# A change to a kernel

A Trainium2 kernel in raw Bass. Each change is traced through the code before it is run; then its result is given, and at the end why.

## The inputs

The reference program's inputs, by name, type and shape:

~~~text
L0_attn_x: float32 [4, 1024, 256]
L0_attn_Wq: float32 [256, 256]
L0_attn_bq: float32 [256]
L0_attn_Wk: float32 [256, 256]
L0_attn_bk: float32 [256]
L0_attn_Wv: float32 [256, 256]
L0_attn_bv: float32 [256]
L0_attn_Wo: float32 [256, 256]
L0_attn_bo: float32 [256]
L0_ffn_wf: float32 [256, 256]
L0_ffn_uf: float32 [256, 256]
L0_ffn_bf: float32 [256]
L0_ffn_wi: float32 [256, 256]
L0_ffn_ui: float32 [256, 256]
L0_ffn_bi: float32 [256]
L0_ffn_wc: float32 [256, 256]
L0_ffn_uc: float32 [256, 256]
L0_ffn_bc: float32 [256]
L0_ffn_wo: float32 [256, 256]
L0_ffn_uo: float32 [256, 256]
L0_ffn_bo: float32 [256]
L0_ffn_in_c: float32 [256]
L0_c: float32 [4, 256]
L0_wmod: float32 [256, 1536]
~~~

## The kernel

This version passes the check below. Parts that the changes do not touch are left out, as marked.

~~~python
from contextlib import ExitStack
import concourse.bass as bass
from concourse import mybir
F32 = mybir.dt.float32
BF16 = mybir.dt.bfloat16
F32R = mybir.dt.float32r
ALU = mybir.AluOpType
ACT = mybir.ActivationFunctionType
AX = mybir.AxisListType
P = 128
BATCH, L, D = 4, 1024, 256
HEADS = 16
DK = D // HEADS
DT = D // P
TT = L // P
HALF = L // 2
GROUPS = HEADS // 2
KT = L // P
STEPS = GROUPS * KT
LEAD = 13
BANKS = 3
RING = 4
STACK = 3 * DK
ROWS = STACK + 3
TILE = 64
VW = DK + 1
# ... lines 27 to 29 left out
GATES = 3
GATE_RING = 4
WQ, WK, WV, WO, WF, WI, WC, WX, UF, UI, UC = range(11)
BQ, BK, BF, BI, BC, C0 = range(6)
BV, BO, BH = range(3)
SA, CA, SB, CB = range(4)
MOD_COLS = (0, 1, 3, 4)
GA, GB = 2, 5
PRODUCTS = ((0, 0), (0, 1), (1, 0))
PIECES = 2
BLOCKS = [(n, h, qk, product[qk]) for n, product in enumerate(PRODUCTS) for h in range(2) for qk in range(2)]
T_ORDER = ((0, 0), (1, 0), (0, 1), (1, 1))
S_ORDER = ((0, 0), (1, 0), (1, 1), (0, 1))
NORM2_STATS = range(20, 24)
# ... lines 44 to 49 stand in the diff
    return [2 * k, 2 * k + 1]
V_CHUNKS = ((0, 4), (5, 5), (6, 6), (7, 7))
# ... lines 52 to 54 left out
BY_ACT = ("maxT", "oT", "hT", "h2T", "qk", "gate", "mod_rows")
class Phase:
# ... lines 57 to 59 left out
    def __init__(self, b, base, split_base, qkv, post, plan=None):
        self.b, self.base, self.split_base, self.qkv, self.post = b, base, split_base, qkv, post
        self.by_turns = plan is not None
        self.plan = self.of_steps() if plan is None else plan
# ... lines 64 to 72 left out
        self.features = [(name, k) for _, name, k in self.plan if name in FEATURES]
        self.at = {step: (name, k) for step, name, k in self.plan}
    def of_steps(self):
        free = [i for i in range(STEPS) if i % KT not in (2, 4)]
        dense = [(n, k) for n, ks in self.POST + self.QKV + self.FFN for k in ks]
        of_next = [n for n, _ in self.QKV]
        plan = []
# ... lines 80 to 85 stand in the diff
            if self.qkv or hp < GROUPS - 1:
                plan.append((hp * KT + 4, "maxT", hp))
        return sorted(plan)
    def place(self, n):
        if self.b >= 0 or n < BESIDE_SCORES:
            return n % (1 + 2 * BANKS)
        return (2 * BANKS, 0, BANKS + 1, BANKS + 2)[(n - BESIDE_SCORES) % (1 + BANKS)]
# ... lines 93 to 97 left out
    def read(self, name, k):
        who = name in BY_ACT
        return self.base[who] + self.order[name, k][who] + 1
# ... lines 101 to 103 left out
        return self.base[0] + self.size[0], self.base[1] + self.size[1]
def planned(*parts):
# ... lines 106 to 112 stand in the diff
               ("gate", range(9, 12)), ("pre", [2, 3]), ("fin", [2, 3]))
def phases():
    before = Phase(-1, (0, 0), 0, True, False, PROLOGUE)
    first = Phase(0, before.end(), 4, True, False)
    start, one = first.end(), Phase(1, (0, 0), 0, True, True)
# ... lines 118 to 123 left out
    after = Phase(BATCH, last.end(), last.split_base + len(last.features), False, True, TAIL)
    return before, first, mid, last, after
def freed(m, n):
    before = 4 * STEPS - 1
# ... lines 128 to 133 left out
def adaln_layer(nc, x, w_all, cols_in, rows_in, cT, wmod_in, pieces, x1_spill, pre_spill, out):
    ctx = ExitStack()
    with ctx:
        def sb(name, shape, dt=F32):
            return ctx.enter_context(nc.sbuf_tensor(name, shape, dt))[:]
        def pb(name, shape, dt=F32):
            return ctx.enter_context(nc.psum_tensor(name, shape, dt))[:]
        def sem(name):
            return ctx.enter_context(nc.semaphore(name))
# ... lines 143 to 146 left out
        w_hi = sb("w_hi", [P, 11, DT, D], F32R)
        w_lo = sb("w_lo", [P, 11, DT, D], F32R)
        uo = sb("uo", [P, DT, D])
        cols = sb("cols", [P, 6, DT])
        rows = sb("rows", [P, 3, D])
        xn = sb("xn", [P, TT, D])
        x1 = sb("x1", [P, TT, D])
        o_tok = sb("o_tok", [P, TT, D])
        f_hi = sb("f_hi", [P, DT, L], F32R)
        f_lo = sb("f_lo", [P, DT, L], F32R)
        cell = sb("cell", [P, DT, L])
        cell_hi = sb("cell_hi", [P, DT, HALF], F32R)
        cell_lo = sb("cell_lo", [P, DT, HALF], F32R)
        cell_sum = sb("cell_sum", [P, DT, HALF])
        gates = sb("gates", [P, GATE_RING, HALF])
# ... lines 162 to 164 left out
        pre = attn
        o_raw = sb("o_raw", [P, HALF])
        inv_sum = sb("inv_sum", [P, 4, 4])
        max_half = sb("max_half", [P, 2, 2 * TT * 2])
        neg_max = sb("neg_max", [P, 2, TT])
        max_rest = sb("max_rest", [P, 2, TT])
        max_parts = sb("max_parts", [P, 2, 3, TT], BF16)
        max_rows = sb("max_rows", [6 * TT, P], F32R)
        cs = sb("cs", [P, DT, BATCH])
# ... lines 174 to 179 stand in the diff
        mean_var = sb("mean_var", [P, 2, TT, 2])
        var_eps = sb("var_eps", [P, 2, TT])
        rstd = sb("rstd", [P, 2, TT])
        minus_half = sb("minus_half", [P, TT])
        ident = sb("ident", [P, P])
        ident_bf = sb("ident_bf", [P, P], BF16)
        wmod = probs.rearrange("p a h l -> p (a h l)")[:, 0:DT * 6 * D].rearrange("p (t n) -> p t n", t=DT)
        silu_wide = probs.rearrange("p a h l -> p (a h l)")[:, DT * 6 * D:].rearrange(
# ... lines 188 to 191 left out
        stack_raw = stack.bitcast(F32)
# ... lines 193 to 205 left out
        qkv_in = sem("qkv_in")
        rest_in = sem("rest_in")
# ... lines 208 to 214 stand in the diff
        ones = sem("ones")
        silu_seq = sem("silu_seq")
        biases_ready = sem("biases_ready")
# ... lines 218 to 223 stand in the diff
        gate_rows = sem("gate_rows")
        mod_ready = sem("mod_ready")
# ... lines 226 to 236 left out
        dve_read = sem("dve_read")
        sums_inverted = sem("sums_inverted")
        stack_in = [sem(f"stack_in{s}") for s in range(RING)]
# ... lines 240 to 245 left out
        ln_done = [sem(f"ln_done{n}") for n in range(2)]
        w_split = sem("w_split")
        rounded = sem("rounded")
        split_features = sem("split_features")
        cell_rounded = sem("cell_rounded")
        cell_split = sem("cell_split")
# ... lines 252 to 254 left out
        res_biased = sem("res_biased")
# ... lines 256 to 262 left out
        cell_ready = sem("cell_ready")
        pre_in = sem("pre_in")
        x1_in = [sem(f"x1_in{n}") for n in range(2)]
        last_tanh = sem("last_tanh")
# ... lines 267 to 274 stand in the diff
            return stack[TILE * h:TILE * (h + 1), slot, 0, :]
        def k_of(slot, h):
            return stack[TILE * h:TILE * (h + 1), slot, 1, :]
        def head_rows(h, r, n, slot, qk):
            return stack_raw[TILE * h + r:TILE * h + r + n, slot, qk, :]
# ... lines 280 to 292 left out
        def _(pe):
            mm = nc.tensor.matmul
# ... lines 295 to 329 left out
            def project_features(dst, et, operands):
                for hi, lo, u in operands:
                    for dt in range(DT):
                        w1, w2 = w_hi[:, u, dt, et * P:(et + 1) * P], w_lo[:, u, dt, et * P:(et + 1) * P]
                        begin, end = (u, dt) == (operands[0][2], 0), (u, dt) == (operands[-1][2], DT - 1)
                        mm(dst, w1, hi[:, dt, :], start=begin, stop=False)
                        mm(dst, w1, lo[:, dt, :], start=False, stop=False)
                        one = mm(dst, w2, hi[:, dt, :], start=False, stop=end)
                return one
# ... lines 339 to 353 left out
            def wait_read(ph, name, k):
                pe.wait_ge(act_read if name in BY_ACT else dve_read, ph.read(name, k))
            def fill(ph, name, k):
# ... lines 357 to 360 left out
                elif (name, k) in ph.beside[:1]:
                    pe.wait_ge(scores_used, 4 * STEPS * BATCH)
                elif not ph.by_turns and n >= back:
                    wait_read(ph, *ph.plan[n - back][1:])
                elif n == 0:
                    wait_past(pe, act_read, ph.base[1])
                    wait_past(pe, dve_read, ph.base[0])
                dst = bank(ph, name, k)
                if name == "norm":
                    pe.wait_ge(acc_used, GROUPS * ph.b + k)
                    for c in range(4):
# ... lines 372 to 378 stand in the diff
                    if ph.by_turns:
                        wait_read(ph, "norm", 0)
                    one = transpose_tokens(dst, o_tok, k)
                elif name == "hT":
                    pe.wait_ge(ln_done[0], 2 * (ph.b + 1) + k // 2 + 1)
                    one = transpose_tokens(dst, xn, k)
                elif name == "h2T":
                    pe.wait_ge(ln_done[1], 2 * (ph.b - 1) + k // 2 + 1)
                    one = transpose_tokens(dst, xn, k)
                elif name == "qk":
                    th = k % 2
                    pe.wait_ge(split_features, ph.split("hT", 2 * th + 1))
                    half = slice(th * HALF, (th + 1) * HALF)
                    one = project_features(dst, k // 4, [(f_hi[:, :, half], f_lo[:, :, half], WQ + k // 2 % 2)])
                elif name == "v":
                    pe.wait_ge(split_features, ph.split("hT", 2 * (k // 2) + 1))
                    one = project_tokens(dst, WV, k)
                elif name == "wo":
                    pe.wait_ge(split_features, ph.split("oT", 2 * (k // 2) + 1))
                    one = project_tokens(dst, WO, k)
# ... lines 399 to 408 stand in the diff
                elif name == "fin":
                    pe.wait_ge(cell_ready, 2 * BATCH + k // 2 + 1)
                    for c in range(2):
                        for dt in range(DT):
                            one = mm(by_token(dst)[:, c, :], cell[:, dt, (2 * k + c) * P:(2 * k + c + 1) * P],
                                     uo[:, dt, :], start=(dt == 0), stop=(dt == DT - 1))
                elif name == "modT":
                    for m in (2 * k, 2 * k + 1):
                        for dt in range(DT):
                            for kt in range(DT):
                                c0 = MOD_COLS[m] * D + dt * P
                                o = (m * DT + dt) * BATCH
                                one = mm(dst[:, o:o + BATCH], wmod[:, kt, c0:c0 + P], silu[:, kt, :],
                                         start=(kt == 0), stop=(kt == DT - 1))
                elif name == "mod_rows":
                    for c in range(2):
                        for kt in range(DT):
                            col = (GA, GB)[k // 2] * D
                            one = mm(by_token(dst)[:, c, :], silu_wide[:, kt, 2 * (k % 2) + c, :],
# ... lines 428 to 446 left out
            pe.wait_ge(silu_ready, 1)
            pe.wait_ge(mod_in, 16)
            for _, name, k in before.plan[:BESIDE_SCORES]:
                if (name, k) == ("qk", 0):
# ... lines 451 to 476 stand in the diff
            pe.wait_ge(scores_used, 32 * GROUPS * BATCH)
            for _, name, k in after.plan:
                fill(after, name, k)
        @block.scalar
        def _(act):
            run = nc.scalar.activation
            def exponentials(ph, i):
                step = STEPS * ph.b + i
                wait_past(act, pv_done, step - 1)
                for n, (h, qh) in enumerate(T_ORDER):
                    m = 4 * i + n
                    act.wait_ge(scoresT_full, 4 * STEPS * ph.b + m + 1)
                    run(probs[:, i % 2, h, qh * HALF:(qh + 1) * HALF], scoresT[m % BANKS],
                        ACT.Exp).then_inc(exp_done, 1)
            def evacuate_output(ph, k):
                act.wait_ge(pv_done, STEPS * ph.b + KT * k)
                nc.scalar.copy(o_raw[:, :], acc[:, :]).then_inc(acc_used, 1)
            def evacuate(ph, name, k):
# ... lines 495 to 497 left out
                src = bank(ph, name, k)
                th, dt = divmod(k, 2)
                half = slice(th * HALF, (th + 1) * HALF)
                if name == "maxT":
                    wait_past(act, max_loaded, 32 * (GROUPS * ph.b + k + 1))
                    nc.scalar.copy(max_rows[:, :], src.bitcast(BF16)[0:6 * TT, 0:P]).then_inc(act_read, 1)
                elif name in FEATURES:
# ... lines 505 to 508 left out
                        wait_past(act, split_done, qk_before(ph, name))
                    if name == "oT":
# ... lines 511 to 517 stand in the diff
                    n, which, et = k, k // 2 % 2, k // 4
                    if n >= 2:
# ... lines 520 to 522 left out
                    run(whole[:, n % 2, :], src, ACT.Identity,
                        bias=cols[:, BQ + which, et:et + 1],
                        scale=1.0 if which else SCALE).then_inc(act_read, 1)
                elif name == "mod_rows":
                    b0 = 2 * (k % 2)
                    nc.scalar.copy(mod_rows[:, k // 2, b0:b0 + 2, :], by_token(src)).then_inc(act_read, 1)
                elif name == "gate":
                    et, gate = k // 3 % 2, k % 3
                    if k == 0:
# ... lines 532 to 538 stand in the diff
                    exponentials(ph, i)
                    if i % KT == 0 and (prior or i):
# ... lines 541 to 544 left out
            run(cs_tanh[:, :, :], cs[:, :, :], ACT.Tanh, scale=0.5).then_inc(cs_tanhed, 1)
            act.wait_ge(qkv_in, 16)
            lo, hi, src = raw[0]
            nc.scalar.copy(w_hi[:, lo:hi, :, :].rearrange("p u t d -> p (u t d)"), src).then_inc(w_rounded, 1)
            act.wait_ge(mod_seq, 1)
            act.wait_ge(biases_ready, 1)
            for _, name, k in before.plan:
                evacuate(before, name, k)
                if (name, k) == ("qk", 3):
# ... lines 554 to 556 left out
                    for block, h, qk, part in BLOCKS:
                        if qk == 0:
# ... lines 559 to 565 stand in the diff
            for _, name, k in after.plan:
                evacuate(after, name, k)
                if name == "fin":
                    act.wait_ge(dve_read, after.read("fin", k))
                    r = result[k]
                    run(r[:, :, :, :], r[:, :, :, :], ACT.Tanh).then_inc(last_tanh, 1)
        @block.vector
        def _(dve):
            v = nc.vector
            def maximum(ph, i, n):
# ... lines 576 to 578 left out
                dve.wait_ge(scores_full, 4 * (STEPS * ph.b + LEAD) + m + 1)
                col = (TT * h + kt) * 2 + kh
                v.tensor_reduce(max_half[:, hp % 2, col:col + 1], scores[m % BANKS][:, :], AX.X,
                                ALU.max).then_inc(scores_used, 1)
            def split_maxima(ph, hp, stage):
# ... lines 584 to 588 left out
                elif stage == 1:
# ... lines 590 to 593 left out
                    v.tensor_tensor(max_rest[:, :, :], neg_max[:, :, :], max_parts[:, :, 0, :],
                                    ALU.subtract).then_inc(max_seq, 1)
                else:
# ... lines 597 to 599 left out
                    v.tensor_tensor(max_parts[:, :, 2, :], max_rest[:, :, :], max_parts[:, :, 1, :],
                                    ALU.subtract).then_inc(max_split, 1)
            def norm_stats(which, src, tiles):
                for n in tiles:
                    one = v.bn_stats(stats[:, which, n, :], src[:, n, :])
                if tiles[-1] % 4 == 3:
# ... lines 606 to 612 stand in the diff
                dve.wait_ge(mean_ready[which], 2 * n + th + 1)
                v.tensor_scalar(var_eps[:, which, 4 * th:4 * th + 4], mean_var[:, which, 4 * th:4 * th + 4, 1], EPS,
                                None, ALU.add).then_inc(var_ready[which], 1)
            def norm_apply(which, n, src, tiles):
                dve.wait_ge(rstd_ready[which], 2 * n + tiles[0] // 4 + 1)
                for t in tiles:
                    one = v.tensor_scalar(xn[:, t, :], src[:, t, :], mean_var[:, which, t, 0:1],
                                          rstd[:, which, t:t + 1], ALU.subtract, ALU.mult)
                if tiles[-1] % 4 == 3:
                    one.then_inc(ln_done[which], 1)
            def split(ph, k):
                dve.wait_ge(act_read, ph.read("qk", k))
                wait_past(dve, parts_out[k % 2], 16 * (k // 2))
                src, hi, lo = whole[:, k % 2, :], parts[:, k % 2, 0, :], parts[:, k % 2, 1, :]
                v.tensor_copy(hi, src).then_inc(split_seq, 1)
                dve.wait_ge(split_seq, k + 1)
                v.tensor_tensor(lo, src, hi.bitcast(F32), ALU.subtract).then_inc(split_done, 1)
            def split_half_tile(ph, name, k):
                th, dt = divmod(k, 2)
                half = slice(th * HALF, (th + 1) * HALF)
# ... lines 633 to 639 left out
            def keep_cell(ph, n):
                th, et = divmod(n, 2)
                f, _, _ = gate_operands(n)
                dve.wait_ge(act_read, ph.read("gate", 3 * n))
                dve.wait_ge(cell_ready, 2 * ph.b + th)
                v.scalar_tensor_tensor(f, f, 1.0, cell[:, et, th * HALF:(th + 1) * HALF], ALU.add,
                                       ALU.mult).then_inc(gate_seq, 1)
            def sum_gates(ph, n):
                th, et = divmod(n, 2)
                f, i, g = gate_operands(n)
                m = 4 * (ph.b - 1) + n
                dve.wait_ge(act_read, ph.read("gate", 3 * n + 2))
                dve.wait_ge(cell_ready, 2 * ph.b + th)
                v.scalar_tensor_tensor(i, i, 1.0, g, ALU.add, ALU.mult).then_inc(gate_seq, 1)
# ... lines 654 to 663 stand in the diff
                    v.reciprocal(inv_sum[:, :, :], o[:, :, :, DK]).then_inc(sums_inverted, 1)
                    dve.wait_ge(sums_inverted, GROUPS * ph.b + k)
                    for h in range(2):
                        head = 2 * hp + h
                        one = v.tensor_tensor(
# ... lines 669 to 672 left out
                    one.then_inc(dve_read, 1)
                elif name == "v":
                    wait_past(dve, v_in[-1], 16 * (ph.b + 1))
                    bias = rows[:, BV, :].rearrange("p (h d) -> p h d", d=DK).unsqueeze(1).to_broadcast(
                        [P, 2, HEADS, DK])
                    one = v.tensor_tensor(v_heads(v_next, 2 * k, 2)[:, :, :, 0:DK],
# ... lines 679 to 768 left out
            v.scalar_tensor_tensor(silu[:, :, :], cs_tanh[:, :, :], 1.0, cs[:, :, :], ALU.add,
                                   ALU.mult).then_inc(silu_seq, 1)
            dve.wait_ge(silu_seq, 1)
            v.tensor_scalar(silu[:, :, :], silu[:, :, :], 0.5, None, ALU.mult).then_inc(silu_ready, 1)
# ... lines 773 to 778 left out
            dve.wait_ge(columns_in, 16)
            v.tensor_scalar(cols[:, BQ, :], cols[:, BQ, :], SCALE, None, ALU.mult)
# ... lines 781 to 786 stand in the diff
                high, low = (u[:, u1:u2, :, :].rearrange("p u t d -> p (u t d)") for u in (w_hi, w_lo))
                dve.wait_ge(w_rounded, 1)
                v.tensor_tensor(low, part, high.bitcast(F32), ALU.subtract).then_inc(w_split, 1)
            def evacuate_modulation(k):
                dve.wait_ge(full, before.full("modT", k))
                v.tensor_copy(modT[:, 2 * k:2 * k + 2, :, :].rearrange("p m t b -> p (m t b)"),
                              bank(before, "modT", k)[:, 2 * k * DT * BATCH:(2 * k + 2) * DT * BATCH]).then_inc(dve_read, 1)
                dve.wait_ge(dve_read, before.read("modT", k))
                v.tensor_scalar(modT[:, 2 * k + 1, :, :], modT[:, 2 * k + 1, :, :], 1.0, None, ALU.add).then_inc(mod_seq, 1)
# ... lines 796 to 801 stand in the diff
                if (name, k) == ("hT", 3):
                    lower_half_of_weights(WV, WO)
                if (name, k) == ("v", 0):
                    dve.wait_ge(bias_in, 48)
                if name == "v":
# ... lines 807 to 815 stand in the diff
                    split_maxima(before, GROUPS - 1, 0)
                if (hp, kt) == (GROUPS + 1, 1):
                    split_maxima(before, GROUPS - 1, 2)
                for n in range(4):
# ... lines 820 to 830 stand in the diff
                if name == "fin":
                    add_last(k)
                elif name in FEATURES:
# ... lines 834 to 854 left out
        def _(pool):
            g = nc.gpsimd
            def split(ph, k):
# ... lines 858 to 864 stand in the diff
                g.tensor_tensor(lo, src, hi.bitcast(F32), ALU.subtract).then_inc(split_done, 1)
            def split_half_tile(ph, name, k):
# ... lines 867 to 925 stand in the diff
                g.tensor_tensor(rstd[:, which, four], var_eps[:, which, four], minus_half[:, four],
                                ALU.pow).then_inc(rstd_ready[which], 1)
# ... lines 928 to 935 stand in the diff
                two = x1[:, 2 * k:2 * k + 2, :]
                g.tensor_tensor(two, attn[:, k % 2, :, :], two, ALU.add).then_inc(x1_ready, 1)
            def add_residual_last(k):
# ... lines 939 to 941 left out
                g.tensor_tensor(r[:, 2:z, :, :], r[:, 2:z, :, :], x1_chunk[:, k % 2, 2:z], ALU.add)
                g.tensor_tensor(r[:, z, :, :], r[:, z, :, :], x1[:, 2 * k:2 * k + 2, :], ALU.add).then_inc(
# ... lines 944 to 950 stand in the diff
                for i in range(STEPS):
                    name, k = ph.at.get(i, (None, 0))
                    if ph.post and i == 1:
                        bias_residual(ph)
                    if not ph.post and i == PREPARE_POST:
                        pool.wait_ge(rest_in, 48)
                        pool.wait_ge(w_split, 2)
# ... lines 958 to 979 left out
                            pattern=[[-1, P]], channel_multiplier=1)
# ... lines 981 to 1000 stand in the diff
            for _, name, k in after.plan:
                if name == "wo":
                    add_residual(after, k)
                if name == "wo" and k % 2:
                    inverse_deviation(1, BATCH - 1, k // 2)
                if (name, k) == ("gate", 5):
# ... lines 1007 to 1013 left out
        def _(sp):
            def load_stack(ph, hp):
                nb, h3 = (ph.b, hp + 3) if hp + 3 < GROUPS else (ph.b + 1, hp + 3 - GROUPS)
                slot = (hp + 3) % RING
# ... lines 1018 to 1026 stand in the diff
                        continue
                    r = block * DK
                    sp.dma_start(head_rows(h, r, DK, slot, qk), part_of[qk, part, h3, h]).then_inc(stack_in[slot], 16)
            def move_values(c, batch, groups_done):
                lo, hi = V_CHUNKS[c]
                wait_past(sp, pv_done, KT * groups_done)
                a, z = 2 * lo * VW, 2 * (hi + 1) * VW
                sp.dma_start(v_now[:, :, a:z], v_next[:, :, a:z]).then_inc(v_in[c], 16)
            def place_maxima(ph, hp):
                slot = (hp + 1) % RING
                sp.wait_ge(act_read, ph.read("maxT", hp))
                for h in range(2):
                    row, half = TILE * h + STACK, 3 * TT
                    sp.dma_start(stack_raw[row:row + 3, slot, 0, :].rearrange("a (q t) -> a q t", t=P),
                                 max_rows.bitcast(F32)[half * h:half * (h + 1), :]
                                 ).then_inc(max_loaded, 16)
# ... lines 1043 to 1064 stand in the diff
                for t in range(BATCH):
                    if t % 2 == 0:
                        sp.wait_ge(result_ready[t // 2], k + 1)
# ... lines 1068 to 1077 stand in the diff
                    if kt == 5 and (ph.qkv or hp < GROUPS - 1):
# ... lines 1079 to 1085 stand in the diff
                        load_residual(ph)
                    if kt == 0 and (ph.qkv or hp + 3 < GROUPS):
# ... lines 1088 to 1111 left out
            for n in range(3):
                sp.dma_start(rows[:, n, :], rows_in[n].partition_broadcast(P)).then_inc(bias_in, 16)
# ... lines 1114 to 1123 left out
            sp.wait_ge(dve_read, before.read("v", 3))
            for c in range(3):
                move_values(c, 0, 0)
            for k in range(4, 8):
                store_parts(before, k)
# ... lines 1129 to 1136 stand in the diff
            sp.wait_ge(scoresT_full, 4 * STEPS * BATCH)
            for t in range(BATCH - 1):
# ... lines 1139 to 1142 left out
            sp.wait_ge(pv_done, STEPS * BATCH)
# ... lines 1144 to 1152 left out
def kernel(**inputs):
# ... lines 1154 to 1171 left out
    args = [nc.dram_tensor(f"in_{n}", v.shape, mybir.dt.from_np(v.dtype), kind="ExternalInput").ap() for n, v in arrays.items()]
    args += [nc.dram_tensor("pieces", (BATCH, 2, 3, D, L), BF16, kind="Internal").ap(),
             nc.dram_tensor("x1_spill", (P, BATCH, TT, D), F32, kind="Internal").ap(),
             nc.dram_tensor("pre_spill", (P, BATCH, TT, D), F32, kind="Internal").ap()]
    args.append(nc.dram_tensor("y", (BATCH, L, D), F32, kind="ExternalOutput").ap())
# ... lines 1177 to 1179 left out
~~~

## The check

Each version is built for the chip and then run in the instruction-level simulator with its race detector on. The run must end, and the outputs must be finite and agree with the reference within bounds. A version can fail by a data race, a semaphore race, a deadlock, NaN or inf, wrong values, a read of memory that it has not written, or a refusal by the build. The simulator fills memory that was never written with NaN and refuses most reads of bytes that still belong to an earlier tile.

## Change 1, to the kernel above

~~~diff
--- before.py
+++ after.py
@@ -44,6 +44,7 @@
 NORM2_MOMENTS = range(24, 26)
 NORM2_APPLY = range(28, 32)
 NORM1_APPLY = range(12, 16)
+FIRST_CELL = 61
 PREPARE_POST = 36
 def pair_of_tiles(i, steps):
     k = steps.index(i)
@@ -80,6 +81,8 @@
         for i, (name, k) in zip(free[2:], dense):
             if self.qkv if name in of_next else self.post:
                 plan.append((i, name, k))
+        if not self.post:
+            plan.append((FIRST_CELL, "from_c0", 0))
         for hp in range(GROUPS):
             if self.post or hp:
                 plan.append((hp * KT + 2, "norm", hp))
@@ -106,7 +109,7 @@
     return [(None, name, k) for name, ks in parts for k in ks]
 PROLOGUE = planned(("modT", [0]), ("hT", range(4)), ("qk", range(4)), ("v", range(4)), ("modT", [1]),
                    ("mod_rows", range(4)), ("qk", range(4, 8)), ("maxT", [GROUPS - 1]))
-BESIDE_SCORES = 13
+BESIDE_SCORES = 18
 FIRST_MAXT = STEPS - LEAD + KT + 2
 TAIL = planned(("norm", [0]), ("oT", range(4)), ("wo", range(4)), ("h2T", [0, 1]), ("gate", range(3)),
                ("h2T", [2, 3]), ("gate", range(3, 6)), ("pre", [0, 1]), ("gate", range(6, 9)), ("fin", [0, 1]),
@@ -174,6 +177,7 @@
         cs_tanh = sb("cs_tanh", [P, DT, BATCH])
         silu = sb("silu", [P, DT, BATCH])
         modT = sb("modT", [P, 4, DT, BATCH])
+        first_bias = sb("first_bias", [P, GATES, DT])
         mod_rows = sb("mod_rows", [P, 2, BATCH, D])
         ga_bo = sb("ga_bo", [P, BATCH, D])
         stats = sb("stats", [P, 2, TT, 6])
@@ -208,7 +212,6 @@
         xn_in = sem("xn_in")
         first_xn_in = [sem(f"first_xn_in{n}") for n in range(2)]
         res_in = sem("res_in")
-        waited = sem("waited")
         zeros = sem("zeros")
         consts = sem("consts")
         filled_once = sem("filled_once")
@@ -218,6 +221,7 @@
         bias_in = sem("bias_in")
         columns_in = sem("columns_in")
         w_rounded = sem("w_rounded")
+        rest_rounded = sem("rest_rounded")
         mod_seq = sem("mod_seq")
         cs_tanhed = sem("cs_tanhed")
         silu_ready = sem("silu_ready")
@@ -267,8 +271,6 @@
         last_gated = sem("last_gated")
         result_ready = [sem(f"result_ready{n}") for n in range(2)]
         out_done = [sem(f"out_done{n}") for n in range(2)]
-        def alone(eng):
-            eng.sem_inc(waited, 1)
         block = ctx.enter_context(nc.Block())
         before, first, mid, last, after = phases()
         def q_of(slot, h):
@@ -372,7 +374,6 @@
                         one = nc.tensor.transpose(dst[:, c * P:(c + 1) * P], o_raw[:, c * P:(c + 1) * P], ident[:, :])
                 elif name == "maxT":
                     pe.wait_ge(max_split, GROUPS * ph.b + k + 2)
-                    alone(pe)
                     one = nc.tensor.transpose(dst.bitcast(BF16)[0:6 * TT, 0:P],
                                               max_parts.rearrange("p h a q -> p (h a q)"), ident_bf[:, :])
                 elif name == "oT":
@@ -399,10 +400,23 @@
                 elif name == "gate":
                     th, et, gate = k // 6, k // 3 % 2, k % 3
                     pe.wait_ge(split_features, ph.split("h2T", 2 * th + 1))
-                    pe.wait_ge(cell_split, 2 * (ph.b - 1) + th + 1)
                     half = slice(th * HALF, (th + 1) * HALF)
-                    one = project_features(dst, et, [(f_hi[:, :, half], f_lo[:, :, half], WF + gate),
-                                                     (cell_hi, cell_lo, UF + gate)])
+                    operands = [(f_hi[:, :, half], f_lo[:, :, half], WF + gate)]
+                    if ph.b > 1:
+                        pe.wait_ge(cell_split, 2 * (ph.b - 2) + th + 1)
+                        operands.append((cell_hi, cell_lo, UF + gate))
+                    one = project_features(dst, et, operands)
+                elif name == "from_c0":
+                    pe.wait_ge(w_split, 4)
+                    pe.wait_ge(columns_in, 16)
+                    for gate in range(GATES):
+                        for et in range(DT):
+                            col = gate * DT + et
+                            for n in range(2 * DT):
+                                w, dt = (w_hi, w_lo)[n // DT], n % DT
+                                one = mm(dst[:, col:col + 1],
+                                         w.bitcast(F32)[:, UF + gate, dt, et * P:(et + 1) * P],
+                                         cols[:, C0, dt:dt + 1], start=(n == 0), stop=(n == 2 * DT - 1))
                 elif name == "pre":
                     pe.wait_ge(split_features, ph.split("h2T", 2 * (k // 2) + 1))
                     one = project_tokens(dst, WX, k)
@@ -451,26 +465,25 @@
                     pe.wait_ge(w_split, 1)
                 if (name, k) == ("v", 0):
                     pe.wait_ge(w_split, 2)
+                if (name, k) == ("mod_rows", 0):
+                    pe.wait_ge(silu_ready, 2)
                 fill(before, name, k)
-            wait_read(before, "qk", 3)
-            wait_read(before, "v", 1)
+            wait_read(before, "mod_rows", 3)
             for i in range(STEPS - LEAD, STEPS):
                 for n in range(4):
                     max_scores(before, i, n)
                 m = BESIDE_SCORES + i - (STEPS - LEAD)
                 if m < len(before.plan) - 1:
                     _, name, k = before.plan[m]
-                    if (name, k) == ("mod_rows", 0):
-                        pe.wait_ge(silu_ready, 2)
                     fill(before, name, k)
                 if i == FIRST_MAXT:
                     pe.wait_ge(act_read, before.end()[1] - 1)
                     pe.wait_ge(dve_read, before.end()[0])
                     fill(before, "maxT", GROUPS - 1)
             steps(first, False)
-            pe.wait_ge(w_split, 6)
+            pe.wait_ge(w_split, 4)
             pe.wait_ge(rest_in, 48)
-            with pe.Fori(1, BATCH - 1) as b:
+            for b in range(1, BATCH - 1):
                 steps(mid(b), True)
             steps(last, True)
             weigh_values(after, 0)
@@ -511,7 +524,6 @@
                         nc.scalar.copy(whole[:, k % 2, :], src).then_inc(act_read, 1)
                     else:
                         t, shift, scale = (ph.b + 1, SA, CA) if name == "hT" else (ph.b - 1, SB, CB)
-                        alone(act)
                         run(whole[:, k % 2, :], src, ACT.Identity, bias=modT[:, shift, dt, bass.ds(t, 1)],
                             scale=modT[:, scale, dt, bass.ds(t, 1)]).then_inc(act_read, 1)
                 elif name == "qk":
@@ -532,7 +544,12 @@
                         act.wait_ge(cell_ready, 2 * ph.b)
                     elif k >= GATE_RING:
                         act.wait_ge(gate_sum, 4 * (ph.b - 1) + (k - GATE_RING) // 3 + 1)
-                    run(gates[:, k % GATE_RING, :], src, ACT.Tanh, bias=cols[:, BF + gate, et:et + 1],
+                    bias = cols[:, BF + gate, et:et + 1]
+                    if ph.b == 1:
+                        if k == 0:
+                            act.wait_ge(dve_read, first.read("from_c0", 0))
+                        bias = first_bias[:, gate, et:et + 1]
+                    run(gates[:, k % GATE_RING, :], src, ACT.Tanh, bias=bias,
                         scale=1.0 if gate == 2 else 0.5).then_inc(act_read, 1)
             def steps(ph, prior):
                 for i in range(STEPS):
@@ -559,7 +576,7 @@
                             act.dma_start(head_rows(h, block * DK, DK, 0, qk),
                                           part_of[qk, part, 0, h]).then_inc(stack_in[0], 16)
             steps(first, False)
-            with act.Fori(1, BATCH - 1) as b:
+            for b in range(1, BATCH - 1):
                 steps(mid(b), True)
             steps(last, True)
             evacuate_output(after, 0)
@@ -606,7 +623,6 @@
                     one.then_inc(stats_ready[which], 1)
             def norm_moments(which, n, th):
                 dve.wait_ge(stats_ready[which], 2 * n + th + 1)
-                alone(dve)
                 for t in range(4 * th, 4 * th + 4):
                     one = v.bn_aggr(mean_var[:, which, t, :], stats[:, which, t, :])
                 one.then_inc(mean_ready[which], 1)
@@ -654,10 +670,15 @@
                 dve.wait_ge(gate_seq, 2 * m + 2)
                 v.tensor_tensor(cell_sum[:, et, :], f, i, ALU.add).then_inc(gate_sum, 1)
             def evacuate(ph, name, k):
-                if name not in ("norm", "v", "wo", "pre"):
+                if name not in ("norm", "v", "wo", "pre", "from_c0"):
                     return
                 dve.wait_ge(full, ph.full(name, k))
                 src = bank(ph, name, k)
+                if name == "from_c0":
+                    for gate in range(GATES):
+                        one = v.scalar_tensor_tensor(first_bias[:, gate, :], src[:, gate * DT:(gate + 1) * DT],
+                                                     1.0 if gate == 2 else 0.5, cols[:, BF + gate, :], ALU.mult, ALU.add)
+                    one.then_inc(dve_read, 1)
                 if name == "norm":
                     hp = (k - 1) % GROUPS
                     o = src.rearrange("p (c j e) -> p c j e", c=4, j=4)
@@ -781,6 +802,9 @@
             v.tensor_scalar(cols[:, BF:BI + 1, :], cols[:, BF:BI + 1, :], 0.5, None, ALU.mult).then_inc(biases_ready, 1)
             for th in range(2):
                 norm_apply(0, 0, xn, range(4 * th, 4 * th + 4))
+            dve.wait_ge(silu_ready, 1)
+            v.tensor_copy(silu_wide[:, :, :, :], silu[:, :, :].unsqueeze(3).to_broadcast(
+                [P, DT, BATCH, P])).then_inc(silu_ready, 1)
             def lower_half_of_weights(u1, u2):
                 lo, hi, src = raw[0]
                 part = src.rearrange("p (u n) -> p u n", u=hi - lo)[:, u1:u2].rearrange("p u n -> p (u n)")
@@ -796,6 +820,7 @@
             for _, name, k in before.plan[:BESIDE_SCORES]:
                 if name == "modT":
                     evacuate_modulation(k)
+                if (name, k) == ("modT", 0):
                     lower_half_of_weights(WQ, WV)
                 if name == "hT":
                     split_half_tile(before, name, k)
@@ -807,9 +832,6 @@
                     evacuate(before, "v", k)
                 if name == "qk":
                     split(before, k)
-            dve.wait_ge(silu_ready, 1)
-            v.tensor_copy(silu_wide[:, :, :, :], silu[:, :, :].unsqueeze(3).to_broadcast(
-                [P, DT, BATCH, P])).then_inc(silu_ready, 1)
             for i in range(STEPS - LEAD, STEPS):
                 hp, kt = divmod(i + LEAD, KT)
                 if (hp, kt) == (GROUPS + 1, 0):
@@ -820,11 +842,9 @@
                     maximum(before, i, n)
                 if (hp, kt) == (GROUPS + 1, 0):
                     split_maxima(before, GROUPS - 1, 1)
-                if i == STEPS - LEAD + 1:
-                    evacuate_modulation(1)
             steps(first)
-            dve.wait_ge(mod_ready, 3)
-            with dve.Fori(1, BATCH - 1) as b:
+            dve.wait_ge(mod_ready, 1)
+            for b in range(1, BATCH - 1):
                 steps(mid(b))
             steps(last)
             for _, name, k in after.plan:
@@ -858,7 +878,6 @@
                 n, m = k, 8 * (ph.b + 1) + k
                 pool.wait_ge(act_read, ph.read("qk", k))
                 wait_past(pool, parts_out[n % 2], 16 * (4 * (ph.b + 1) + n // 2))
-                alone(pool)
                 src, hi, lo = whole[:, n % 2, :], parts[:, n % 2, 0, :], parts[:, n % 2, 1, :]
                 g.tensor_scalar(hi, src, 1.0, 0.0, ALU.mult, ALU.add).then_inc(split_seq, 1)
                 pool.wait_ge(split_seq, m + 1)
@@ -867,59 +886,58 @@
                 th, dt = divmod(k, 2)
                 half = slice(th * HALF, (th + 1) * HALF)
                 pool.wait_ge(act_read, ph.read(name, k))
-                alone(pool)
                 g.tensor_scalar(f_hi[:, dt, half], whole[:, k % 2, :], 1.0, 0.0, ALU.mult, ALU.add).then_inc(rounded, 1)
                 pool.wait_ge(rounded, ph.split(name, k))
                 g.tensor_tensor(f_lo[:, dt, half], whole[:, k % 2, :], f_hi[:, dt, half].bitcast(F32),
                                 ALU.subtract).then_inc(split_features, 1)
             def split_weights(n):
                 lo, hi, src = raw[n]
-                u1, u2 = (u[:, lo:hi, :, :].rearrange("p u t d -> p (u t d)") for u in (w_hi, w_lo))
-                g.tensor_scalar(u1, src, 1.0, 0.0, ALU.mult, ALU.add).then_inc(w_split, 1)
-                pool.wait_ge(w_split, 2 * n + 1)
-                g.tensor_tensor(u2, src, u1.bitcast(F32), ALU.subtract).then_inc(w_split, 1)
+                src = src.rearrange("p (u n) -> p u n", u=hi - lo)
+                for u in range(lo, hi):
+                    u1, u2 = (w[:, u, :, :].rearrange("p t d -> p (t d)") for w in (w_hi, w_lo))
+                    g.tensor_scalar(u1, src[:, u - lo, :], 1.0, 0.0, ALU.mult, ALU.add).then_inc(rest_rounded, 1)
+                    pool.wait_ge(rest_rounded, u - WO + 1)
+                    one = g.tensor_tensor(u2, src[:, u - lo, :], u1.bitcast(F32), ALU.subtract)
+                one.then_inc(w_split, 1)
             def split_cell(t, th):
                 half = slice(th * HALF, (th + 1) * HALF)
                 g.tensor_scalar(cell_hi, cell[:, :, half], 1.0, 0.0, ALU.mult, ALU.add).then_inc(cell_rounded, 1)
-                pool.wait_ge(cell_rounded, 2 * t + th + 1)
+                pool.wait_ge(cell_rounded, 2 * (t - 1) + th + 1)
                 g.tensor_tensor(cell_lo, cell[:, :, half], cell_hi.bitcast(F32), ALU.subtract).then_inc(cell_split, 1)
             def advance_cell(ph, th):
-                if th == 0:
+                if th == 0 and ph.b > 1:
                     pool.wait_ge(full, ph.full("gate", 5))
-                    alone(pool)
                     split_cell(ph.b - 1, 1)
                 halve_cell(ph, th)
                 if th == 1:
                     pool.wait_ge(full, ph.full("gate", 11))
-                    alone(pool)
                     pool.wait_ge(cell_ready, 2 * ph.b + 1)
-                    alone(pool)
                     split_cell(ph.b, 0)
             def start_cell():
-                pool.wait_ge(w_split, 6)
+                pool.wait_ge(w_split, 4)
                 for et in range(DT):
                     g.tensor_scalar(cell[:, et, :], cols[:, C0, et:et + 1].to_broadcast([P, L]), 1.0, 0.0, ALU.mult,
                                     ALU.add).then_inc(cell_ready, 1)
-                pool.wait_ge(cell_ready, 2)
-                split_cell(0, 0)
             def limit_gates():
                 pool.wait_ge(bias_in, 48)
                 pool.wait_ge(act_read, before.read("mod_rows", 3))
                 for n in range(2):
-                    gate, sign, done = mod_rows[:, n], ga_bo, 4 * n
-                    g.tensor_scalar(sign, gate, 0.0, 2.0, ALU.is_ge, ALU.mult).then_inc(gate_rows, 1)
-                    pool.wait_ge(gate_rows, done + 1)
-                    g.tensor_scalar(sign, sign, 1.0, -1.0, ALU.mult, ALU.add).then_inc(gate_rows, 1)
-                    pool.wait_ge(gate_rows, done + 2)
-                    g.tensor_tensor(gate, gate, sign, ALU.mult).then_inc(gate_rows, 1)
-                    pool.wait_ge(gate_rows, done + 3)
-                    g.tensor_scalar(gate, gate, 0.25, 1.0, ALU.max, ALU.mult).then_inc(gate_rows, 1)
-                    pool.wait_ge(gate_rows, done + 4)
-                    g.tensor_tensor(gate, gate, sign, ALU.mult).then_inc(mod_ready, 1)
-                    pool.wait_ge(mod_ready, n + 1)
-                g.tensor_tensor(ga_bo, mod_rows[:, 0, :, :], rows[:, BO:BO + 1, :].to_broadcast([P, BATCH, D]),
-                                ALU.mult).then_inc(mod_ready, 1)
-                pool.wait_ge(mod_ready, 3)
+                    for b in range(BATCH):
+                        gate, sign, done = mod_rows[:, n, b, :], ga_bo[:, b, :], 5 * (BATCH * n + b)
+                        g.tensor_scalar(sign, gate, 0.0, 2.0, ALU.is_ge, ALU.mult).then_inc(gate_rows, 1)
+                        pool.wait_ge(gate_rows, done + 1)
+                        g.tensor_scalar(sign, sign, 1.0, -1.0, ALU.mult, ALU.add).then_inc(gate_rows, 1)
+                        pool.wait_ge(gate_rows, done + 2)
+                        g.tensor_tensor(gate, gate, sign, ALU.mult).then_inc(gate_rows, 1)
+                        pool.wait_ge(gate_rows, done + 3)
+                        g.tensor_scalar(gate, gate, 0.25, 1.0, ALU.max, ALU.mult).then_inc(gate_rows, 1)
+                        pool.wait_ge(gate_rows, done + 4)
+                        g.tensor_tensor(gate, gate, sign, ALU.mult).then_inc(gate_rows, 1)
+                        pool.wait_ge(gate_rows, done + 5)
+                for b in range(BATCH):
+                    one = g.tensor_tensor(ga_bo[:, b, :], mod_rows[:, 0, b, :], rows[:, BO, :], ALU.mult)
+                one.then_inc(mod_ready, 1)
+                pool.wait_ge(mod_ready, 1)
             def inverse_deviation(which, n, th):
                 pool.wait_ge(var_ready[which], 2 * n + th + 1)
                 four = slice(4 * th, 4 * th + 4)
@@ -928,8 +946,10 @@
             def bias_residual(ph):
                 t = ph.b - 1
                 pool.wait_ge(res_in, 16 * ph.b)
-                g.tensor_tensor(x1[:, :, :], x1[:, :, :], ga_bo[:, bass.ds(t, 1), :].to_broadcast([P, TT, D]),
-                                ALU.add).then_inc(res_biased, 1)
+                for k in range(4):
+                    two = x1[:, 2 * k:2 * k + 2, :]
+                    one = g.tensor_tensor(two, two, ga_bo[:, bass.ds(t, 1), :].to_broadcast([P, 2, D]), ALU.add)
+                one.then_inc(res_biased, 1)
             def add_residual(ph, k):
                 pool.wait_ge(dve_read, ph.read("wo", k))
                 pool.wait_ge(res_biased, ph.b)
@@ -944,7 +964,6 @@
                     result_ready[1], 1)
             def halve_cell(ph, th):
                 pool.wait_ge(gate_sum, 4 * (ph.b - 1) + 2 * th + 2)
-                alone(pool)
                 g.tensor_scalar(cell[:, :, th * HALF:(th + 1) * HALF], cell_sum[:, :, :], 0.5, 0.0, ALU.mult,
                                 ALU.add).then_inc(cell_ready, 1)
             def steps(ph):
@@ -981,20 +1000,22 @@
             g.affine_select(out=ident_bf[:, :], in_=ident_bf[:, :], compare_op=ALU.not_equal, fill=1.0, base=0,
                             pattern=[[-1, P]], channel_multiplier=1).then_inc(consts, 1)
             pool.wait_ge(consts, 1)
-            def ones_of_keys(n, s0, s1):
-                for h in range(2):
-                    one = g.memset(stack_raw[TILE * h + TILE // 2:TILE * (h + 1), s0:s1, 1, :], 1.0)
+            def ones_of_keys(n, slots):
+                for slot in slots:
+                    for h in range(2):
+                        one = g.memset(stack_raw[TILE * h + TILE // 2:TILE * (h + 1), slot, 1, :], 1.0)
                 one.then_inc(ones, 1)
                 pool.wait_ge(ones, n)
-            ones_of_keys(1, 0, 1)
+            ones_of_keys(1, [0])
             for th in range(2):
                 inverse_deviation(0, 0, th)
+            pool.wait_ge(ln_done[0], 2)
+            ones_of_keys(2, range(1, RING))
             pool.wait_ge(split_done, 4)
-            ones_of_keys(2, 1, RING)
             for k in range(4, 8):
                 split(before, k)
             steps(first)
-            with pool.Fori(1, BATCH - 1) as b:
+            for b in range(1, BATCH - 1):
                 steps(mid(b))
             steps(last)
             bias_residual(after)
@@ -1018,9 +1039,7 @@
                 if h3 in (0, GROUPS // 2):
                     for n in range(2):
                         sp.wait_ge(parts_out[n], 64 * nb + (32 if h3 == 0 else 64))
-                        alone(sp)
                 wait_past(sp, scoresT_full, 4 * KT * (GROUPS * ph.b + hp))
-                alone(sp)
                 part_of = halves[bass.ds(nb, 1)].rearrange("o k c (g h d) t -> (o k) c g h d t", g=GROUPS, h=2)
                 for block, h, qk, part in BLOCKS:
                     if (ph.by_turns, h3, qk) == (True, 0, 0):
@@ -1043,22 +1062,18 @@
             def store_parts(ph, k):
                 et, which, th = k // 4, k // 2 % 2, k % 2
                 sp.wait_ge(split_done, 8 * (ph.b + 1) + k + 1)
-                alone(sp)
                 dst = halves[bass.ds(ph.b + 1, 1), which, :, et * P:(et + 1) * P, th * HALF:(th + 1) * HALF]
                 sp.dma_start(dst.rearrange("o c p t -> p (o c) t"), parts.bitcast(F32)[:, k % 2, :, :]).then_inc(parts_out[k % 2], 16)
             def load_residual(ph):
                 sp.wait_ge(act_read, ph.base[1])
-                alone(sp)
                 sp.dma_start(x1[:, :, :], tokens(x[bass.ds(ph.b - 1, 1)].rearrange("o n d -> (o n) d"))).then_inc(res_in, 16)
             def store_pre(ph, k):
                 t = ph.b - 1
                 sp.wait_ge(dve_read, ph.read("pre", k))
-                alone(sp)
                 sp.dma_start(pre_spill[:, bass.ds(t, 1), 2 * k:2 * k + 2, :].rearrange("p o n d -> p (o n) d"),
                              pre[:, k % 2, :, :]).then_inc(pre_out[k % 2], 16)
             def store_x1(ph):
                 sp.wait_ge(x1_ready, 4 * ph.b)
-                alone(sp)
                 sp.dma_start(x1_spill[:, bass.ds(ph.b - 1, 1), :, :].rearrange("p o n d -> p (o n) d"),
                              x1[:, :, :]).then_inc(x1_out, 16)
             def store_result(k):
@@ -1068,10 +1083,8 @@
                     sp.dma_start(tokens(out[t])[:, 2 * k:2 * k + 2, :], result[k][:, t]).then_inc(out_done[k % 2], 16)
             def spilled(ph):
                 sp.wait_ge(x1_out, 16 * ph.b)
-                alone(sp)
                 for n in range(2):
                     sp.wait_ge(pre_out[n], 32 * ph.b)
-                    alone(sp)
             def steps(ph):
                 for i in range(STEPS):
                     hp, kt = divmod(i, KT)
@@ -1079,7 +1092,6 @@
                         place_maxima(ph, hp)
                     if i == 0 and ph.qkv:
                         sp.wait_ge(act_read, ph.base[1])
-                        alone(sp)
                         sp.dma_start(xn[:, :, :], tokens(x[bass.ds(ph.b + 1, 1)].rearrange("o n d -> (o n) d"))
                                      ).then_inc(xn_in, 16)
                     if i == 0 and ph.post:
@@ -1129,8 +1141,8 @@
             load_stack(before, 7)
             place_maxima(before, GROUPS - 1)
             steps(first)
-            sp.wait_ge(w_split, 6)
-            with sp.Fori(1, BATCH - 1) as b:
+            sp.wait_ge(w_split, 4)
+            for b in range(1, BATCH - 1):
                 steps(mid(b))
             steps(last)
             load_residual(after)
~~~

### Trace

1. The diff, in order.
   - `FIRST_CELL = 61`; plan entry `from_c0` in the phase without post work.
   - `BESIDE_SCORES` 13 to 18; tile `first_bias` [P,3,2].
   - `waited` and `alone` go; `rest_rounded` comes.
   - PE: `gate` uses cell operands only for `ph.b > 1`; new `from_c0` matmuls; `mod_rows` waits `silu_ready` 2 earlier; the wait before scores becomes `mod_rows` 3; `w_split` 6 to 4; Fori unrolled on all engines.
   - ACT: gate bias from `first_bias` in batch 1.
   - DVE: evacuates `from_c0`; silu_wide copy and `evacuate_modulation(1)` move earlier; `mod_ready` 3 to 1.
   - Pool: `split_weights`, `limit_gates`, `bias_residual` and the ones memsets are cut into pieces; cell splits are renumbered.
   - SP: `w_split` 4.

2. `w_split`. DVE's two `lower_half_of_weights` give 1 and 2. Pool waits for 2, then each `split_weights` gives one, so the end is 4 (before, two each: 6). Inside, `rest_rounded` counts single weights: u=3 waits 3-3+1=1, u=10 waits 8. The increment sits on the last subtract only. The Trainium skill's GPSIMD page says each core runs its own share in order and an instruction completes when all eight cores have, so the last one completing covers the earlier ones. PE, SP and `start_cell` all wait for 4. Counts agree.

3. Does `from_c0` collide in the plan? Step 61 has 61 % 8 = 5, a free step, but in the first phase the late dense steps belong to FFN names, which are skipped. The neighbours are norm at 58 and maxT at 60. It sorts last, so its DVE read number follows norm's; `first.end()` counts it, and later bases shift with it. Phase 1 waits for those bases at n == 0.

4. The `from_c0` matmuls: `w.bitcast(F32)[:, UF + gate, dt, ...]` is [128,128], and `cols[:, C0, dt:dt + 1]` is [128,1], both fp32; fp32 matmuls are already used for `fin`. Column `gate*2+et` goes 0 to 5. Each column is a group of four: n=0,1 with w_hi, n=2,3 with w_lo. Does the next start spoil an earlier column? The skill's PSUM page says first_mm clears bits, not data, and the earlier group has ended. C0 is row 5 of `cols`, and the visible scalings touch BQ, BF and BI only. `columns_in` and `w_split` 4 cover the first reads. Legal and ordered.

5. The evacuation: one PSUM input `src[:, gate*2:gate*2+2]`, one SBUF input. f and i: 0.5·Uc0 + cols, with cols already halved; gate 2: 1.0·Uc0 + BC. ACT then computes tanh(scale·x + bias) with scale 0.5, 0.5, 1.0. This matches 0.5(Wx + Uc0 + b). ACT waits `dve_read` at `first.read("from_c0", 0)` before gate 0 of batch 1. The DVE block does not return, and the tail of its following if-chain is left out; the printed branches test names.

6. Could `cols` BF be read before its in-place halving on DVE lands? The halving increments `biases_ready`, ACT waits for that before its evacuations, and DVE later waits for `act_read`. Ordered.

7. Cell numbers. Batch 1, th=0: no split, halve gives `cell_ready` 3. th=1: halve gives 4, wait for 3, `split_cell(1,0)`: rounded 1, split 1. Batch 2, th=0: `split_cell(1,1)` waits 2·0+1+1=2, split 2; th=1 gives 3. Batch 3: 4 and 5. PE in batch 2 waits 1 and 2, batch 3 waits 3 and 4, the tail 5 and 6. For the tail, the Pool call after gate 5 is left out; with `ph.b` 4 the formula gives 6. Overwriting `cell_hi` still waits for gate 5 or 11 of the phase that reads it.

8. Batch 1 drops the wait on gate 5 before halving `cell`. Readers of `cell` there are only DVE's `keep_cell`, and `gate_sum` covers it. `keep_cell` waits `cell_ready` 2 and 3; start_cell gives 2. `project_features` with one operand has begin at (WF+gate,0) and end at (WF+gate,1). Closed.

9. Prologue banks with 18 early entries: modT 0 in bank 0; hT in 1-4; qk 0-3 in 5,6,0,1; v in 2,3,4,5; modT 1 in 6; mod_rows in 0,1,2,3. The scores start after `mod_rows` 3 is read; ACT reads mod_rows in plan order, so the three mod_rows banks among the scores' banks are free, and the earlier users were waited for by the fills that replaced them. Then qk 4-7 take 6,0,4,5, whose last users are modT 1, mod_rows 0, v 2 and v 3. Three of these are read by DVE. Does PE wait for them? The fill branch for plans by turns is left out, and `place` is the only printed rule. The old plan needed distances 7, 7, 4, 4 for its first four fills beside the scores, so a single fixed distance would not describe it exactly; the lines printed do not show a fault.

10. `silu_wide`: DVE waits `silu_ready` 1, copies, increments to 2; PE waits 2 before mod_rows 0. It lies after wmod in `probs`, 3072 + 1024 of 4096 elements, so the copy does not touch wmod. ACT writes `probs` only after scoresT, which follow mod_rows on PE. DVE evacuates modT 0, v 0-3, modT 1 in plan order, so its read numbers hold. `lower_half_of_weights(WQ, WV)` now sits behind modT 0 alone, so it runs once.

11. Deadlock in the prologue? PE now waits for ACT's mod_rows 3. ACT first issues stack loads after qk 3, which need stores of split parts, produced by DVE and SP from qk 0-3. None of that needs scores. PE's `mod_rows` needs DVE's copy, placed before the plan loop. No cycle among printed lines.

12. `ones_of_keys(2, ...)` now runs after `ln_done[0]` 2 instead of `split_done` 4. Could the memset overwrite anything live in slots 1-3? The raw views are left out; the printed waits before `start_cell` and before the residual load point to x1 and cell for the rest weights, not the stack. The total of `ones` is still 2.

13. `limit_gates`: done = 5·(4n+b), five increments each; n=0,b=0 waits 1 to 5, n=1,b=3 starts at 35 and ends at 40. `ga_bo` as scratch is final only after 40, then rewritten; `mod_ready` gets 1, and DVE and Pool wait for 1. `bias_residual` gives one `res_biased` per batch still.

14. Removing `alone` drops increments of `waited`, and no printed line waits on it. Unrolled b gives integers, so `if ph.b == 1` is decided at build. `first_bias` adds 24 bytes a partition.

15. Weighing: the riskiest new accesses are qk 4 writing bank 6 after modT 1, whose wait is unseen, and `first_bias` read by ACT, closed by `act.wait_ge(dve_read, first.read("from_c0", 0))`. Nothing printed fails, so the forecast is a pass.

Verdict before the run: it passes the check (chance of passing: 73 in 100).

### Result

The version passed the check. It also gave the right result on a Trainium2 chip.

## Why change 1 passed

A near version deadlocked:

~~~text
DeadlockException: Deadlock detected!
simulate(): machine quiescent with 29 timeline(s) still parked — deadlock:
  core 0 I-11487: parked on SemWait { wait: SyncWait { sync_type: semaphore, id: 127, ant_name: Some("scores_full"), wait_mode: sem_ge_imm, wait_value: Some(297), wait_reg: None }, receive_overhead_ns: 7 }
  core 0 I-14082: parked on SemWait { wait: SyncWait { sync_type: semaphore, id: 107, ant_name: Some("res_in"), wait_mode: sem_ge_imm, wait_value: Some(16), wait_reg: None }, receive_overhead_ns: 35 }
[cut]
~~~

From that version to this one:

~~~diff
--- before.py
+++ after.py
@@ -45,5 +45,5 @@
 NORM2_APPLY = range(28, 32)
 NORM1_APPLY = range(12, 16)
-FIRST_CELL = 60
+FIRST_CELL = 61
 PREPARE_POST = 36
 def pair_of_tiles(i, steps):
~~~

The easiest place to break is the choice of step for `from_c0`. The lookup `self.at = {step: (name, k) for step, name, k in self.plan}` holds one entry per step, while the plan itself, whose length and order feed the counts, holds every entry. `FIRST_CELL = 61` keeps the entry alone on its step: 61 % 8 = 5, whereas the first phase puts `norm` 7 at 7·8+2 = 58 and `maxT` 7 at 7·8+4 = 60.

With 60, both entries share a step. Sorted, `("from_c0", 0)` precedes `("maxT", 7)`, so `maxT` overwrites it in the dictionary. `from_c0` is then never issued, but it still counts in the plan before `maxT`, so the waits numbered from it ask for one fill too many.

The near run fits. `scores_full` 297 = 4·13 + 4·61 + 1: the first phase's step 61, just after the shared step. `res_in` 16 is Pool's `bias_residual` of batch 1, whose load stands on SP behind `place_maxima` at step 61, waiting for `maxT` 7. Likely PE stopped first, at the fill of `maxT` 7, where it waits for the read of `from_c0`, the plan entry before it; the cut message does not name it. The rule comes from the code. The reported chip result is also right.

The trace in hindsight. The forecast was right. Step 3 decided it: it put `norm` at 58, `maxT` at 60 and `from_c0` alone at 61, which is the difference between the two versions. It did not say what a shared step would do, namely drop an entry from `self.at` while the plan still counts it. The matmul columns of step 4 and the bias scales of step 5 recount correctly, as do the cell numbers of step 7 (1 to 5 through batch 3). Step 3's claim that no other entry takes step 61, step 5's rest of the if-chain, and steps 9 and 12 rested in part on left-out lines. The pass settles those doubts for the simulated run.

To carry over. When an entry is added to a schedule that is counted as a list but looked up by step in a dictionary, check that no other entry has the same step, because the lost one is still counted by the waits.
